# A change to a kernel

A Trainium2 kernel in raw Bass. Each change is traced through the code before it is run; then its result is given, and at the end why.

## The inputs

The reference program's inputs, by name, type and shape:

~~~text
x: float32 [16, 128, 128]
ctx_1024: float32 [16, 77, 128]
g_xattn: float32 [1]
g_ffn: float32 [1]
L0_xattn_Wq: float32 [128, 128]
L0_xattn_Wk: float32 [128, 128]
L0_xattn_Wv: float32 [128, 128]
L0_xattn_gru_wih: float32 [384, 128]
L0_xattn_gru_whh: float32 [384, 128]
L0_xattn_gru_bih: float32 [384]
L0_xattn_gru_bhh: float32 [384]
L0_xattn_slot_norm_w: float32 [128]
L0_xattn_input_norm_w: float32 [128]
L0_ffn_Wg: float32 [128, 8]
L0_ffn_W_in: float32 [8, 128, 512]
L0_ffn_W_out: float32 [8, 256, 128]
~~~

## The kernel

This version passes the check below. Parts that the changes do not touch are left out, as marked.

~~~python
from contextlib import ExitStack
import concourse.bass as bass
from concourse import mybir
F32 = mybir.dt.float32
BF16 = mybir.dt.bfloat16
I32 = mybir.dt.int32
ALU = mybir.AluOpType
ACT = mybir.ActivationFunctionType
AX = mybir.AxisListType
P = 128
D = 128
K = 128
NUM_ITERS = 3
LN_EPS = 1e-5
# ... lines 15 to 17 left out
GB = 4
GN = GB * K
TOPK = 2
def flamingo_block(nc, x, ctx_in, g_xattn, g_ffn, Wq, Wk, Wv, wih, whh, bih, bhh, slot_w, input_w, Wg, W_in, W_out,
                   out):
    B, _, _ = x.shape
    M = ctx_in.shape[1]
    E = Wg.shape[1]
    F = W_out.shape[1]
    G = B // GB
    NS = G * NUM_ITERS
    CAP = -(-TOPK * B * K * 5 // (4 * E))
    CH = CAP // P
    WIN = 2 * CAP
# ... lines 32 to 38 left out
    NCT = [6, 5, 5]
# ... lines 40 to 42 left out
    with ExitStack() as st:
        def sb(name, shape, dt=F32):
            return st.enter_context(nc.sbuf_tensor(name, shape, dt))
# ... lines 46 to 48 left out
        windows = nc.dram_tensor("windows", [E * WIN, ROW], F32, kind="Internal").ap()
        x_tok = sb("x_tok", [P, B, D])
        ctx_tok = sb("ctx_tok", [M, B, D])
        wq_sb = sb("wq_sb", [P, D])
        wk_sb = sb("wk_sb", [P, D])
        wv_sb = sb("wv_sb", [P, D])
        wih_sb = sb("wih_sb", [P, 3, D])
        whh_sb = sb("whh_sb", [P, 3, D])
        wg_sb = sb("wg_sb", [P, E])
        prow = sb("prow", [8, D])
        gts = sb("gts", [P, 2])
        tg = sb("tg", [P, 2])
        win_w = sb("win_w", [P, 2, 2 * F])
        wout_w = sb("wout_w", [P, 2, FC, D])
        ident = sb("ident", [P, P])
# ... lines 64 to 70 left out
        cols = sb("cols", [P, 8])
        hcols = sb("hcols", [P, 6])
        rzb = sb("rzb", [P, 2])
        wvT = sb("wvT", [P, D])
        mT = sb("mT", [P, D])
# ... lines 76 to 82 stand in the diff
        cms = sb("cms", [M, B])
        rstd_c = sb("rstd_c", [M, B])
        st6 = sb("st6", [P, B, 6])
        mv0 = sb("mv0", [P, B, 2])
        vi0 = sb("vi0", [P, B])
# ... lines 88 to 93 stand in the diff
        ssum = sb("ssum", [P, GB])
        sjunk = sb("sjunk", [P, GB, D])
        sms = sb("sms", [P, GB])
        scores = sb("scores", [P, GB, M])
# ... lines 98 to 111 left out
        cand = sb("cand", [P, GN])
        diff = sb("diff", [P, GN])
        gdiff = sb("gdiff", [P, GN])
# ... lines 115 to 123 stand in the diff
        osum = sb("osum", [P, TOPK * E])
        before = sb("before", [P, G + 1, TOPK * E], BF16)
        earg = sb("earg", [P, GB, E])
# ... lines 127 to 129 left out
        nw_i = sb("nw_i", [P, GB], I32)
        nw_y = sb("nw_y", [P, GB])
        nw_t = sb("nw_t", [P, GB])
        prod = sb("prod", [P, GB, TOPK, E])
# ... lines 134 to 156 left out
        bank = [st.enter_context(nc.psum_tensor(f"bank{i}", [P, 512], F32)) for i in range(8)]
        score_ps, turn_ps = bank[0], bank[1]
# ... lines 159 to 161 left out
        names = ("ld_rows ld_wqk ld_wv ld_whh ld_wih ld_wg ld_g consts ident_ok pre_mm pre_act pre_dve cols_ok "
                 "csq_ok csum_ok cms_ok rstdc_ok st0_ok mv0_ok ve0_ok rs0_ok sq0_ok sqe_ok rstd_ready slots0_ok "
                 "hcols_ok biases_ok tg_ok vones_ok "
# ... lines 165 to 171 stand in the diff
        S = {n: sem(n) for n in names}
        ld_share = [sem(f"ld_share{g}") for g in range(G)]
# ... lines 174 to 202 stand in the diff
            sp.wait_ge(S["consts"], 4)
            for e in range(E):
                dst = windows[e * WIN + CAP:(e + 1) * WIN, :].rearrange("(p c) r -> p (c r)", c=CH)
                sp.dma_start(dst, zeros[:]).then_inc(S["zeroed"], 16)
            for g in range(TOPK * G):
                sp.dma_start(shares[g * GN:(g + 1) * GN, :].rearrange("(p c) d -> p (c d)", c=GB),
                             zeros[:, 0:GN]).then_inc(S["prefilled"], 16)
            sp.wait_ge(S["start_ok"], 1)
            sp.wait_ge(S["scattered"], 16 * B * TOPK)
            for e in range(E):
                first = sp.value_load(start[0:1, e:e + 1], min_val=e * WIN, max_val=e * WIN + CAP)
                if e >= 2:
                    sp.wait_ge(S["winT_done"], e - 1)
                    sp.wait_ge(S["gate_ok"], e - 1)
# ... lines 217 to 219 left out
                if e >= 2:
                    sp.wait_ge(S["unit_done"], 2 * FC * (e - 1))
                    sp.dma_start(win_w[:, e % 2, :], W_in[e]).then_inc(S[f"ld_win{e % 2}"], 16)
                    sp.wait_ge(S["outB_done"], e - 1)
                    sp.dma_start(wout_w[:, e % 2], W_out[e].rearrange("(c p) h -> p c h", p=P))\
                        .then_inc(S[f"ld_wout{e % 2}"], 16)
            for k in range(2):
                sp.wait_ge(S[f"shared{k}"], 16 * CH * E // 2)
# ... lines 228 to 233 left out
            for g in range(G):
                sp.wait_ge(S["out_ready"], g + 1)
                sp.dma_start(out[g * GB:(g + 1) * GB].rearrange("b p d -> p b d"),
                             x1[:, g * GB:(g + 1) * GB, :]).then_inc(S["stored"], 16)
            sp.wait_ge(S["stored"], 16 * G)
        @block.gpsimd
        def _(pool):
            pool.memset(neg_half[:], -0.5).then_inc(S["consts"], 1)
            pool.memset(ident[:], 0.0).then_inc(S["ident_ok"], 1)
# ... lines 243 to 248 stand in the diff
                               pattern=[[1, P]], channel_multiplier=-1).then_inc(S["consts"], 1)
            pool.memset(zeros[:], 0.0).then_inc(S["consts"], 1)
# ... lines 251 to 255 left out
                      allow_small_or_imprecise_dtypes=True).then_inc(S["consts"], 1)
            pool.iota(rows_sb[:, :, TOK1], [[P, B]], base=1, channel_multiplier=1,
# ... lines 258 to 279 stand in the diff
                pool.wait_ge(S["rstd_ready"], G + s - 2)
                pool.tensor_scalar(sms[:], ssum[:], 1.0 / D, RMS_EPS, ALU.mult, ALU.add)\
                    .then_inc(S["sms_ready"], 1)
                pool.wait_ge(S["sms_ready"], s - 1)
                pool.wait_ge(S["scores_out"], s)
# ... lines 285 to 290 stand in the diff
                    pool.wait_ge(S["zeroed"], 16 * E)
                for b in range(g * GB, (g + 1) * GB):
                    for k in range(TOPK):
# ... lines 294 to 298 left out
            for e in range(E):
                pool.wait_ge(S["idx_ok"], e + 1)
                if e == 0:
                    pool.wait_ge(S["prefilled"], 16 * TOPK * G)
# ... lines 303 to 309 left out
        def _(act):
            def load_x(g):
                act.dma_start(x_tok[:, g * GB:(g + 1) * GB, :],
                              x[g * GB:(g + 1) * GB].rearrange("b p d -> p b d")).then_inc(ld_x[g], 16)
# ... lines 314 to 326 stand in the diff
                for b in range(g * GB, (g + 1) * GB):
                    act.wait_ge(ld_ctx[0 if b < CT0[1] else 1 if b < CT0[2] else 2], 16)
                    last = nc.scalar.activation(csq[:, b, :], ctx_tok[:, b, :], ACT.Square,
                                                accum_out=csum[:, b:b + 1])
                last.then_inc(S["csum_ok"], 1)
            def take(i):
                what, part, bk, who = jobs[i]
                act.wait_ge(S["pre_mm"], i + 1)
                if what == "ctxT":
                    b0, n = CT0[part], NCT[part]
                    src, dst = bank[bk][:, 0:n * M], ctxT[:, b0:b0 + n, :].rearrange("p b m -> p (b m)")
                elif what == "slots0T":
                    src = bank[bk][:]
                    dst = slotsT[:, part * GB:(part + 1) * GB, :].rearrange("p b k -> p (b k)")
                else:
                    src = bank[bk][:, 0:3 * D]
# ... lines 343 to 358 stand in the diff
                if not isinstance(s, int) or s >= 2:
                    act.wait_ge(S["upd_done"], s - 1)
# ... lines 361 to 374 left out
            def candidate(s):
                act.wait_ge(S["narg_ready"], s + 1)
                if not isinstance(s, int) or s >= 1:
                    act.wait_ge(S["state_ready"], s)
                nc.scalar.activation(cand[:], narg[:], ACT.Tanh, bias=cols[:, 2:3]).then_inc(S["cand_ready"], 1)
            def step(s, g, with_stats=True, with_next=True):
# ... lines 381 to 385 left out
                nc.scalar.activation(updT[:], bank[2][:], ACT.Copy).then_inc(S["updT_out"], 1)
# ... lines 387 to 389 left out
                if not isinstance(s, int) or s >= 1:
                    act.wait_ge(S["rhn_ok"], s)
                nc.scalar.activation(hnb[:], hn_ps[:], ACT.Identity, bias=hcols[:, 5:6], scale=0.5)\
# ... lines 393 to 413 stand in the diff
                last.then_inc(S["rows_ready"], 1)
            def route_exp(g):
# ... lines 416 to 423 stand in the diff
            nc.scalar.activation(tg[:], gts[:], ACT.Tanh).then_inc(S["tg_ok"], 1)
            for s in range(NS - 2):
                step(s, s % G, with_stats=s >= 2)
            step(NS - 2, 2, with_stats=False)
# ... lines 428 to 437 stand in the diff
                if e >= 2:
                    act.wait_ge(S["unit_done"], 2 * FC * (e - 1))
                nc.scalar.activation(winT[:, e % 2, 0:4 * P], bank[4][:], ACT.Copy)
# ... lines 441 to 457 left out
        def _(pe):
            def prepare(i):
                what, part, bk, who = jobs[i]
                for k in range(i):
                    if jobs[k][2] == bk:
                        pe.wait_ge(*taken(k))
                if what == "params":
                    pe.wait_ge(S["ld_rows"], 64)
                    nc.tensor.transpose(bank[bk][:, 0:8], prow[:], ident[0:8, 0:8])
                    pe.wait_ge(S["ld_wqk"], 32)
                    nc.tensor.matmul(bank[bk][:, 256:384], wk_sb[:], wq_sb[:], start=True, stop=True)
                    pe.wait_ge(S["ld_wv"], 16)
                    last = nc.tensor.transpose(bank[bk][:, 128:256], wv_sb[:], ident[:])
                elif what == "ctxT":
                    pe.wait_ge(S["ident_ok"], 2)
                    pe.wait_ge(ld_ctx[part], 16)
                    for n in range(NCT[part]):
                        last = nc.tensor.transpose(bank[bk][:, n * M:(n + 1) * M], ctx_tok[:, CT0[part] + n, :],
                                                   ident[0:M, 0:M])
                elif what == "slots0T":
                    pe.wait_ge(S["slots0_ok"], part + 1)
# ... lines 479 to 484 stand in the diff
                    b0, n = CT0[part], NCT[part]
                    last = nc.tensor.matmul(bank[bk][:, 0:n * M], mT[:],
                                            ctxT[:, b0:b0 + n, :].rearrange("p b m -> p (b m)"),
                                            start=True, stop=True)
                elif what == "v":
                    pe.wait_ge(*taken(job("params", 0)))
                    last_b = part * GB + GB - 1
                    pe.wait_ge(*taken(job("ctxT", 0 if last_b < CT0[1] else 1 if last_b < CT0[2] else 2)))
                    for j in range(GB):
                        last = nc.tensor.matmul(bank[bk][0:M, j * D:(j + 1) * D], ctxT[:, part * GB + j, :], wvT[:],
                                                start=True, stop=True)
                else:
                    pe.wait_ge(S["ld_" + what[:3]], 16)
                    w = {"whhT": whh_sb, "wihT": wih_sb}[what]
                    for c in range(3):
                        last = nc.tensor.transpose(bank[bk][:, c * D:(c + 1) * D], w[:, c, :], ident[:])
                last.then_inc(S["pre_mm"], 1)
            def score(s, g):
                if not isinstance(s, int) or s >= 1:
                    pe.wait_ge(S["scores_out"], s)
                if not isinstance(s, int) or s >= G:
# ... lines 506 to 512 stand in the diff
                pe.wait_ge(S["scores_out"], s + 1)
                if stats_before is not None:
# ... lines 515 to 518 left out
            def turn_state(s, g):
                pe.wait_ge(S["state_ready"], s + 1)
                for j in range(GB):
                    last = nc.tensor.transpose(turn_ps[:, j * D:(j + 1) * D], slotsT[:, g * GB + j, :], ident[:])
                last.then_inc(S["state_turned"], 1)
# ... lines 524 to 550 left out
            def gates_x(s):
                pe.wait_ge(S["updT_out"], s + 1)
                nc.tensor.matmul(hr_ps[:], wihT[:, 0, :], updT[:], start=False, stop=True).then_inc(S["r_gate"], 1)
                nc.tensor.matmul(hz_ps[:], wihT[:, 1, :], updT[:], start=False, stop=True).then_inc(S["z_gate"], 1)
# ... lines 555 to 580 stand in the diff
                for j in range(1, GB):
                    for k in range(j, GB):
                        nc.tensor.matmul(o[:, k * W:(k + 1) * W], ones_b[:], now[:, (j - 1) * W:j * W],
                                         start=False, stop=False, skip_group_check=True)
                nc.tensor.matmul(o, tri[:], now, start=False, stop=True).then_inc(S["rank_done"], 1)
# ... lines 586 to 594 stand in the diff
            def step(s, g, stats_before):
# ... lines 596 to 604 left out
            for s in range(NS - 2):
# ... lines 606 to 628 stand in the diff
            def turn_window(e):
# ... lines 630 to 672 left out
        def _(dve):
            def bc(ap, n):
                return ap.unsqueeze(ap.ndim).to_broadcast(list(ap.shape) + [n])
            nc.vector.memset(before[:, 0, :], 0.0).then_inc(S["before_ok"], 1)
            nc.vector.memset(rows_sb[:, :, D + 1:ROW], 0.0).then_inc(S["vones_ok"], 1)
            nc.vector.memset(v_one[:, :, D:D + 1], 1.0).then_inc(S["vones_ok"], 1)
            def norm_x(g):
                dve.wait_ge(ld_x[g], 16)
                for b in range(g * GB, (g + 1) * GB):
                    last = nc.vector.bn_stats(st6[:, b, :], x_tok[:, b, :])
                last.then_inc(S["st0_ok"], 1)
                dve.wait_ge(S["st0_ok"], g + 1)
                for b in range(g * GB, (g + 1) * GB):
                    last = nc.vector.bn_aggr(mv0[:, b, :], st6[:, b, :])
                last.then_inc(S["mv0_ok"], 1)
                c = slice(g * GB, (g + 1) * GB)
                dve.wait_ge(S["mv0_ok"], g + 1)
                nc.vector.tensor_scalar(ve0[:, c], mv0[:, c, 1], LN_EPS, None, ALU.add).then_inc(S["ve0_ok"], 1)
                dve.wait_ge(S["ve0_ok"], g + 1)
                nc.vector.reciprocal(vi0[:, c], ve0[:, c]).then_inc(S["sq0_ok"], 1)
                dve.wait_ge(S["sq0_ok"], 2 * g + 1)
# ... lines 694 to 703 stand in the diff
                        .then_inc(S["cols_ok"], 1)
                    nc.vector.tensor_scalar(mT[:], bank[bk][:, 256:384], cols[:, 7:8], SCALE, ALU.mult, ALU.mult)\
# ... lines 706 to 735 stand in the diff
                nc.vector.tensor_reduce(nmax_raw[:], turn_ps[0:M, :].rearrange("p (b k) -> p b k", k=K), AX.X,
# ... lines 737 to 742 left out
            def norm_probs(s, g):
                dve.wait_ge(S["exp_done"], s + 1)
                nc.vector.reciprocal(zinv[:], zsum[:]).then_inc(S["zinv_ok"], 1)
                dve.wait_ge(S["zinv_ok"], s + 1)
                nc.vector.tensor_tensor(probs[:, g % 2], probs[:, g % 2], bc(zinv[:], K), ALU.mult)\
                    .then_inc(S["probs_ready"], 1)
            def norm_update(s):
                dve.wait_ge(S["upd_done"], s + 1)
                for h in range(2):
                    src = bank[2 + h][:].rearrange("p (b w) -> p b w", w=256)[:, :, D]
# ... lines 753 to 759 left out
                for h in range(2):
                    src = bank[2 + h][:].rearrange("p (b w) -> p b w", w=256)[:, :, 0:D]
# ... lines 762 to 769 left out
            def cand_arg(s):
# ... lines 771 to 774 left out
                nc.vector.tensor_tensor(narg[:], rhn[:], xn_ps[:], ALU.add).then_inc(S["narg_ready"], 1)
            def new_state(s, g):
                state = slotsT[:, g * GB:(g + 1) * GB, :].rearrange("p b k -> p (b k)")
                dve.wait_ge(S["cand_ready"], s + 1)
                nc.vector.tensor_tensor(diff[:], state, cand[:], ALU.subtract).then_inc(S["diff_ok"], 1)
# ... lines 780 to 784 left out
                nc.vector.scalar_tensor_tensor(state, gdiff[:], 0.5, cand[:], ALU.mult, ALU.add)\
                    .then_inc(S["state_ready"], 1)
# ... lines 787 to 800 left out
            def link(ins):
                n_ft[0] += 1
                ins.then_inc(S["ft"], 1)
                dve.wait_ge(S["ft"], n_ft[0])
            def residual(g):
                c = slice(g * GB, (g + 1) * GB)
                dve.wait_ge(S["state_turned"], NS - G + g + 1)
                dve.wait_ge(S["tg_ok"], 2)
# ... lines 809 to 814 stand in the diff
                link(last)
# ... lines 816 to 856 stand in the diff
                link(nc.vector.tensor_reduce(rk, prod[:], AX.X, ALU.add))
                nc.vector.tensor_scalar(far[:], rk, float(CAP), FAR, ALU.is_ge, ALU.mult)
                nc.vector.tensor_tensor(dest_f[:, :, 0], brow[:, :, 0], rk[:, :, 0], ALU.subtract)
                link(nc.vector.scalar_tensor_tensor(dest_f[:, :, 1], rk[:, :, 1], 1.0, brow[:, :, 1], ALU.add,
                                                    ALU.add))
                nc.vector.tensor_tensor(dest[:, c, :], dest_f[:], far[:], ALU.add)
                dve.wait_ge(S["ex_ok"], g + 1)
                link(nc.vector.tensor_reduce(pz[:], ex[:], AX.X, ALU.add))
# ... lines 865 to 879 stand in the diff
            cand_arg(s - 1)
            norm_update(s)
            scale_scores(s + 1, 3)
            residual(0)
# ... lines 884 to 905 stand in the diff
            nc.vector.tensor_tensor(start[:], first_row[:], start_f[:], ALU.subtract)\
                .then_inc(S["start_ok"], 1)
            def expert_rows(e):
# ... lines 909 to 931 left out
                nc.vector.tensor_tensor(idx[:, e % 2, :], m_t[:], m_z[:], ALU.add).then_inc(S["idx_ok"], 1)
                nc.vector.scalar_tensor_tensor(m_g[:, e % 2, :], m_d[:], tg[:, 1:2], m_i[:], ALU.mult, ALU.mult)\
                    .then_inc(S["gate_ok"], 1)
            def take_out(e, h):
# ... lines 936 to 938 left out
                nc.vector.tensor_tensor(y[:, e % 2, c0:c1, :],
                                        bank[6 + h][:, 0:(c1 - c0) * D].rearrange("p (c d) -> p c d", d=D),
                                        bc(m_g[:, e % 2, c0:c1], D), ALU.mult).then_inc(S["y_ready"], 1)
            for e in range(E):
                expert_rows(e)
                for u in range(2 * FC):
# ... lines 945 to 950 left out
                    nc.vector.tensor_tensor(hid[:, e % 2, f, c0:c1], act_a[:, q % 2, 0:c1 - c0],
                                            bank[2 * (q % 2) + 1][:, 0:c1 - c0], ALU.mult).then_inc(S["hid_done"], 1)
# ... lines 953 to 981 left out
~~~

## The check

Each version is built for the chip and then run in the instruction-level simulator with its race detector on. The run must end, and the outputs must be finite and agree with the reference within bounds. A version can fail by a data race, a semaphore race, a deadlock, NaN or inf, wrong values, a read of memory that it has not written, or a refusal by the build. The simulator fills memory that was never written with NaN and refuses most reads of bytes that still belong to an earlier tile. The race detector takes semaphore waits and drains, with what follows from them, as order. Queue order serves between TensorE's matmuls and transposes, except in the row-tile case below; on another engine it does not order a compute instruction's write after an earlier compute instruction's read, whatever the distance. It also counts as data races, when nothing orders them, two engines on one PSUM bank and 32-partition quadrant, reads included; two matmuls from different row tiles of one tiling mode into one bank and quadrant; and two Pool instructions in which different Q7 cores both read or both write the same 16 partitions, the cores being counted from each operand's start partition. A wait on an engine's compute instruction covers its earlier compute instructions. Most reads of SBUF or PSUM bytes last written under another tensor's name are refused, padding included.

## Change 1, to the kernel above

~~~diff
--- before.py
+++ after.py
@@ -76,7 +76,7 @@
         wihT = sb("wihT", [P, 3, D])
         whhT = sb("whhT", [P, 3, D])
         ctxT = sb("ctxT", [P, B, M])
-        score_w = sb("score_w", [P, B, M])
+        score_w = sb("score_w", [P, B, M + E])
         v_one = sb("v_one", [M, B, D + 1])
         csq = sb("csq", [M, B, D])
         csum = sb("csum", [M, B])
@@ -88,6 +88,7 @@
         ve0 = sb("ve0", [P, B])
         rs0 = sb("rs0", [P, B])
         sq0 = sb("sq0", [P, B])
+        std0 = sb("std0", [P, B])
         slots0 = sb("slots0", [P, B, D])
         slotsT = sb("slotsT", [P, B, K])
         rstd = sb("rstd", [P, B])
@@ -115,9 +116,11 @@
         x1 = sb("x1", [P, B, D])
         rows_sb = sb("rows_sb", [P, B, ROW])
         mv1 = sb("mv1", [P, B, 2])
-        ve1 = sb("ve1", [P, GB])
+        ve1 = sb("ve1", [P, G, GB])
         rs1 = sb("rs1", [P, B])
-        rowsT = sb("rowsT", [P, GN])
+        centre = sb("centre", [P, P])
+        xw = sb("xw", [P, B, E])
+        logit = sb("logit", [P, GB, E])
         srt = sb("srt", [P, GB, E])
         who = sb("who", [P, GB, E], mybir.dt.uint32)
         oh = sb("oh", [P, 2, GB, TOPK, E], BF16)
@@ -165,7 +168,7 @@
                  "upd_done upd_out updT_done updT_out state_turned stats_sum sms_ready scores_done scores_out "
                  "scoresT_done nmaxraw_ok nmax_ready exp_done zinv_ok probs_ready asum_ok ainv_ok hn_done hn_out "
                  "r_gate z_gate n_gate r_done z_done rhn_ok narg_ready cand_ready diff_ok gdiff_ok state_ready "
-                 "x1_ready st1_ok mv1_ok ve1_ok rs1_ok rows_ready rowsT_done rowsT_out lg_done ft earg_ok ex_ok "
+                 "x1_ready st1_ok mv1_ok ve1_ok rs1_ok rows_ready lg_done logit_ok centre_ok wgc_ok std0_ok xw_ok nmr_ok ft earg_ok ex_ok "
                  "oh_ok before_ok rank_out rank_done dest_ok cnt_done start_ok zeroed prefilled scattered "
                  "win_read0 win_read1 winT_done winT_out unit_done gelu_done hid_done outA_done outB_done "
                  "moe idx_ok gate_ok y_ready shared0 shared1 sum_ok out_ready stored ld_win0 ld_win1 ld_wout0 ld_wout1 tf").split()
@@ -174,29 +177,36 @@
         ld_ctx = [sem(f"ld_ctx{c}") for c in range(3)]
         ld_x = [sem(f"ld_x{g}") for g in range(G)]
         block = st.enter_context(nc.Block())
-        jobs = [("ctxT", 0, 1, "act"), ("slots0T", 0, 4, "act"), ("params", 0, 0, "dve"), ("score_w", 0, 5, "dve"),
-                ("ctxT", 1, 2, "act"), ("ctxT", 2, 3, "act"), ("v", 0, 6, "dve"), ("slots0T", 1, 7, "act"),
-                ("whhT", 0, 4, "act"), ("wihT", 0, 5, "act"), ("v", 1, 6, "dve"), ("score_w", 1, 2, "dve"),
-                ("slots0T", 2, 3, "act"), ("v", 2, 7, "dve"), ("score_w", 2, 4, "dve"), ("v", 3, 5, "dve"),
-                ("slots0T", 3, 6, "act")]
-        FIRST = 9
+        jobs = [("ctxT", 0, 1, "act"), ("params", 0, 0, "dve"), ("slots0T", 0, 4, "act"), ("score_w", 0, 5, "dve"),
+                ("ctxT", 1, 2, "act"), ("ctxT", 2, 3, "act"), ("router", 0, 6, "dve"), ("v", 0, 7, "dve"),
+                ("slots0T", 1, 4, "act"), ("whhT", 0, 5, "act"), ("wihT", 0, 6, "act"), ("v", 1, 2, "dve"),
+                ("score_w", 1, 3, "dve"), ("slots0T", 2, 4, "act"), ("v", 2, 7, "dve"), ("score_w", 2, 5, "dve"),
+                ("v", 3, 6, "dve"), ("slots0T", 3, 4, "act")]
+        FIRST = 7
         def taken(i):
             return S["pre_" + jobs[i][3]], sum(j[3] == jobs[i][3] for j in jobs[:i + 1])
         def job(what, part):
             return [j[:2] for j in jobs].index((what, part))
         @block.sync
         def _(sp):
-            for c in range(3):
+            def load_ctx(c):
                 c0, n = CT0[c], NCT[c]
                 sp.dma_start(ctx_tok[:, c0:c0 + n, :], ctx_in[c0:c0 + n].rearrange("b m d -> m b d"))\
                     .then_inc(ld_ctx[c], 16)
-                if c == 0:
-                    sp.dma_start(wk_sb[:], Wk).then_inc(S["ld_wqk"], 16)
-                    sp.dma_start(wq_sb[:], Wq).then_inc(S["ld_wqk"], 16)
-                    sp.dma_start(wv_sb[:], Wv).then_inc(S["ld_wv"], 16)
+            load_ctx(0)
+            sp.dma_start(wk_sb[:], Wk).then_inc(S["ld_wqk"], 16)
+            sp.dma_start(wq_sb[:], Wq).then_inc(S["ld_wqk"], 16)
+            for i, v in enumerate((slot_w, input_w)):
+                sp.dma_start(prow[6 + i:7 + i, :], v.rearrange("(a p) -> a p", a=1)).then_inc(S["ld_rows"], 16)
+            sp.dma_start(wv_sb[:], Wv).then_inc(S["ld_wv"], 16)
+            sp.dma_start(wg_sb[:], Wg).then_inc(S["ld_wg"], 16)
+            load_ctx(1)
+            load_ctx(2)
             sp.dma_start(whh_sb[:], whh.rearrange("(c p) d -> p c d", p=P)).then_inc(S["ld_whh"], 16)
             sp.dma_start(wih_sb[:], wih.rearrange("(c p) d -> p c d", p=P)).then_inc(S["ld_wih"], 16)
-            sp.dma_start(wg_sb[:], Wg).then_inc(S["ld_wg"], 16)
+            for i, v in enumerate((g_xattn, g_ffn)):
+                sp.dma_start(gts[:, i:i + 1], v.rearrange("(a b) -> a b", a=1).to_broadcast([P, 1]))\
+                    .then_inc(S["ld_g"], 16)
             for e in range(2):
                 sp.dma_start(win_w[:, e, :], W_in[e]).then_inc(S[f"ld_win{e}"], 16)
                 sp.dma_start(wout_w[:, e], W_out[e].rearrange("(c p) h -> p c h", p=P)).then_inc(S[f"ld_wout{e}"], 16)
@@ -243,6 +253,8 @@
             pool.wait_ge(S["ident_ok"], 1)
             pool.affine_select(out=ident[:], in_=ident[:], compare_op=ALU.not_equal, fill=1.0, base=0,
                                pattern=[[-1, P]], channel_multiplier=1).then_inc(S["ident_ok"], 1)
+            pool.wait_ge(S["ident_ok"], 2)
+            pool.tensor_scalar(centre[:], ident[:], -1.0 / D, None, ALU.add).then_inc(S["centre_ok"], 1)
             pool.memset(ones_b[:], 1.0).then_inc(S["consts"], 1)
             pool.wait_ge(S["consts"], 2)
             pool.affine_select(out=tri[:], in_=ones_b[:], compare_op=ALU.is_gt, fill=0.0, base=0,
@@ -258,22 +270,31 @@
                       allow_small_or_imprecise_dtypes=True).then_inc(S["consts"], 1)
             def power(dst, src, n, done):
                 pool.tensor_tensor(dst, src, neg_half[0:dst.shape[0], 0:n], ALU.pow).then_inc(done, 1)
-            for g in range(G):
+            def rstd_x(g):
+                pool.wait_ge(S["ve0_ok"], g + 1)
+                power(rs0[:, g * GB:(g + 1) * GB], ve0[:, g * GB:(g + 1) * GB], GB, S["rs0_ok"])
+            def rstd_slots(g):
+                pool.wait_ge(S["sqe_ok"], g + 1)
+                power(rstd[:, g * GB:(g + 1) * GB], sq0[:, g * GB:(g + 1) * GB], GB, S["rstd_ready"])
+            def rstd_ctx(g):
                 c = slice(g * GB, (g + 1) * GB)
-                pool.wait_ge(S["ve0_ok"], g + 1)
-                power(rs0[:, c], ve0[:, c], GB, S["rs0_ok"])
-                pool.wait_ge(S["rs0_ok"], g + 1)
-                for b in range(g * GB, (g + 1) * GB):
-                    last = pool.tensor_scalar(slots0[:, b, :], x_tok[:, b, :], mv0[:, b, 0:1], rs0[:, b:b + 1],
-                                              ALU.subtract, ALU.mult)
-                last.then_inc(S["slots0_ok"], 1)
                 pool.wait_ge(S["csum_ok"], g + 1)
                 pool.tensor_scalar(cms[:, c], csum[:, c], 1.0 / D, RMS_EPS, ALU.mult, ALU.add)\
                     .then_inc(S["cms_ok"], 1)
                 pool.wait_ge(S["cms_ok"], g + 1)
                 power(rstd_c[:, c], cms[:, c], GB, S["rstdc_ok"])
-                pool.wait_ge(S["sqe_ok"], g + 1)
-                power(rstd[:, c], sq0[:, c], GB, S["rstd_ready"])
+            rstd_x(0)
+            rstd_slots(0)
+            rstd_x(1)
+            rstd_ctx(0)
+            rstd_slots(1)
+            rstd_x(2)
+            rstd_ctx(1)
+            rstd_x(3)
+            rstd_slots(2)
+            rstd_ctx(2)
+            rstd_slots(3)
+            rstd_ctx(3)
             def step(s, g):
                 c = slice((g - 2) % G * GB, (g - 2) % G * GB + GB)
                 pool.wait_ge(S["stats_sum"], s - 1)
@@ -285,6 +306,9 @@
                 power(rstd[:, c], sms[:], GB, S["rstd_ready"])
             for s in range(2, NS - 2):
                 step(s, s % G)
+            for g in range(2):
+                pool.wait_ge(S["ve1_ok"], g + 1)
+                power(rs1[:, g * GB:(g + 1) * GB], ve1[:, g, :], GB, S["rs1_ok"])
             def place(g):
                 pool.wait_ge(S["dest_ok"], g + 1)
                 if g == 0:
@@ -314,13 +338,8 @@
             load_x(0)
             for i, v in enumerate((bih, bhh)):
                 act.dma_start(prow[3 * i:3 * i + 3, :], v.rearrange("(c p) -> c p", p=D)).then_inc(S["ld_rows"], 16)
-            for i, v in enumerate((slot_w, input_w)):
-                act.dma_start(prow[6 + i:7 + i, :], v.rearrange("(a p) -> a p", a=1)).then_inc(S["ld_rows"], 16)
             for g in range(1, G):
                 load_x(g)
-            for i, v in enumerate((g_xattn, g_ffn)):
-                act.dma_start(gts[:, i:i + 1], v.rearrange("(a b) -> a b", a=1).to_broadcast([P, 1]))\
-                    .then_inc(S["ld_g"], 16)
             act.wait_ge(S["consts"], 1)
             nc.scalar.activation(tg[:, 0:1], neg_half[:, 0:1], ACT.Exp).then_inc(S["tg_ok"], 1)
             def context_squares(g):
@@ -343,16 +362,11 @@
                     dst = {"whhT": whhT, "wihT": wihT}[what][:].rearrange("p c d -> p (c d)")
                 nc.scalar.activation(dst, src, ACT.Copy).then_inc(S["pre_act"], 1)
             context_squares(0)
-            take(0)
-            take(1)
+            for i in (0, 2, 4, 5):
+                take(i)
             context_squares(1)
-            take(4)
-            take(5)
-            take(7)
-            take(8)
-            take(9)
-            context_squares(2)
-            context_squares(3)
+            for i in (8, 9):
+                take(i)
             def exps(s, g):
                 par = g % 2
                 act.wait_ge(S["nmax_ready"], s + 1)
@@ -393,21 +407,14 @@
                     .then_inc(S["hn_out"], 1)
                 if with_next:
                     exps(s + 1, (g + 1) % G)
-                else:
-                    rows_out(0)
                 act.wait_ge(S["r_gate"], s + 1)
                 nc.scalar.activation(tr[:], hr_ps[:], ACT.Tanh, bias=rzb[:, 0:1], scale=0.5).then_inc(S["r_done"], 1)
                 act.wait_ge(S["z_gate"], s + 1)
                 if not isinstance(s, int) or s >= 1:
                     act.wait_ge(S["gdiff_ok"], s)
                 nc.scalar.activation(tz[:], hz_ps[:], ACT.Tanh, bias=rzb[:, 1:2], scale=0.5).then_inc(S["z_done"], 1)
-            def rows_out(g):
-                act.wait_ge(S["rowsT_done"], g + 1)
-                if g:
-                    act.wait_ge(S["lg_done"], g)
-                nc.scalar.activation(rowsT[:], bank[0][:], ACT.Copy).then_inc(S["rowsT_out"], 1)
             def rows(g):
-                act.wait_ge(S["rs1_ok"], g + 1)
+                act.wait_ge(S["nmr_ok"], g + 1)
                 for b in range(g * GB, (g + 1) * GB):
                     last = nc.scalar.activation(rows_sb[:, b, 0:D], x1[:, b, :], ACT.Identity,
                                                 bias=nmr[:, b:b + 1], scale=rs1[:, b:b + 1])
@@ -416,8 +423,11 @@
                 act.wait_ge(S["earg_ok"], g + 1)
                 nc.scalar.activation(ex[:], earg[:], ACT.Exp).then_inc(S["ex_ok"], 1)
             exps(0, 0)
-            take(12)
-            take(16)
+            take(10)
+            context_squares(2)
+            context_squares(3)
+            take(13)
+            take(17)
             act.wait_ge(S["biases_ok"], 1)
             act.wait_ge(S["ld_g"], 32)
             act.wait_ge(S["tg_ok"], 1)
@@ -428,10 +438,11 @@
             rows(0)
             step(NS - 1, 3, with_stats=False, with_next=False)
             route_exp(0)
+            rows(1)
             candidate(NS - 1)
-            for g in range(1, G):
+            route_exp(1)
+            for g in range(2, G):
                 rows(g)
-                rows_out(g)
                 route_exp(g)
             def turn_out(e):
                 act.wait_ge(S["winT_done"], e + 1)
@@ -479,6 +490,10 @@
                     for j in range(GB):
                         last = nc.tensor.transpose(bank[bk][:, j * K:(j + 1) * K], slots0[:, part * GB + j, :],
                                                    ident[:])
+                elif what == "router":
+                    pe.wait_ge(S["ld_wg"], 16)
+                    pe.wait_ge(S["centre_ok"], 1)
+                    last = nc.tensor.matmul(bank[bk][:, 0:E], centre[:], wg_sb[:], start=True, stop=True)
                 elif what == "score_w":
                     pe.wait_ge(*taken(job("params", 0)))
                     pe.wait_ge(*taken(job("ctxT", part)))
@@ -506,7 +521,7 @@
                     pe.wait_ge(S["state_ready"], s - G + 1)
                 for j in range(GB):
                     b = g * GB + j
-                    last = nc.tensor.matmul(score_ps[:, j * M:(j + 1) * M], slotsT[:, b, :], score_w[:, b, :],
+                    last = nc.tensor.matmul(score_ps[:, j * (M + E):(j + 1) * (M + E)], slotsT[:, b, :], score_w[:, b, :],
                                             start=True, stop=True)
                 last.then_inc(S["scores_done"], 1)
             def turn_scores(s, stats_before):
@@ -555,26 +570,22 @@
                 if not isinstance(s, int) or s >= 1:
                     pe.wait_ge(S["narg_ready"], s)
                 nc.tensor.matmul(xn_ps[:], wihT[:, 2, :], updT[:], start=True, stop=True).then_inc(S["n_gate"], 1)
-            def turn_rows(g):
-                pe.wait_ge(S["rows_ready"], g + 1)
+            def logits(g):
+                pe.wait_ge(S["state_ready"], NS - G + g + 1)
+                pe.wait_ge(S["scores_out"], NS)
                 if g:
-                    pe.wait_ge(S["rowsT_out"], g)
+                    pe.wait_ge(S["logit_ok"], g)
                 for j in range(GB):
-                    last = nc.tensor.transpose(bank[0][:, j * P:(j + 1) * P], rows_sb[:, g * GB + j, 0:D], ident[:])
-                last.then_inc(S["rowsT_done"], 1)
-            def logits(g):
-                pe.wait_ge(S["rowsT_out"], g + 1)
-                if g:
-                    pe.wait_ge(S["rank_out"], g)
-                for j in range(GB):
-                    last = nc.tensor.matmul(bank[3][:, j * E:(j + 1) * E], rowsT[:, j * P:(j + 1) * P], wg_sb[:],
-                                            start=True, stop=True)
+                    last = nc.tensor.matmul(bank[0][:, 384 + j * E:384 + (j + 1) * E], slotsT[:, g * GB + j, :],
+                                            score_w[:, 0, M:M + E], start=True, stop=True)
                 last.then_inc(S["lg_done"], 1)
             def ranks(g):
                 W = TOPK * E
-                o = bank[3][:, 256:256 + GB * W]
+                o = bank[3][:, 0:GB * W]
                 now = oh[:, g % 2].rearrange("p t k e -> p (t k e)")
                 pe.wait_ge(S["before_ok"], g + 1)
+                if g:
+                    pe.wait_ge(S["rank_out"], g)
                 pe.wait_ge(S["oh_ok"], g + 1)
                 nc.tensor.matmul(o, ones_b[:], before[:, g, :].unsqueeze(1).to_broadcast([P, GB, W]),
                                  start=True, stop=False)
@@ -586,9 +597,10 @@
             for i in range(FIRST):
                 prepare(i)
             score(0, 0)
-            prepare(FIRST)
+            for i in range(FIRST, FIRST + 3):
+                prepare(i)
             turn_scores(0, None)
-            for i in range(FIRST + 1, len(jobs)):
+            for i in range(FIRST + 3, len(jobs)):
                 prepare(i)
             pe.wait_ge(*taken(len(jobs) - 1))
             pe.wait_ge(*taken(job("v", 3)))
@@ -606,23 +618,24 @@
                 step(s, s % G, (S["stats_sum"], s - 1) if s >= 2 else None)
             step(NS - 2, 2, (S["x1_ready"], 1))
             s, g = NS - 1, 3
+            logits(0)
             update(s, g)
             turn_state(s - 2, 1)
             turn_update(s)
             gate_hn(s, g)
-            pe.wait_ge(S["ld_wg"], 16)
-            turn_rows(0)
             gates_h(s, g)
-            logits(0)
             gates_x(s)
             ranks(0)
-            for g in range(1, G):
-                if g + 1 < G:
-                    pe.wait_ge(S["x1_ready"], g + 1)
-                    turn_state(NS - G + g + 1, g + 1)
-                turn_rows(g)
-                logits(g)
-                ranks(g)
+            logits(1)
+            pe.wait_ge(S["x1_ready"], 2)
+            turn_state(NS - 2, 2)
+            logits(2)
+            ranks(1)
+            logits(3)
+            pe.wait_ge(S["x1_ready"], 3)
+            turn_state(NS - 1, 3)
+            ranks(2)
+            ranks(3)
             pe.wait_ge(S["before_ok"], G + 1)
             nc.tensor.matmul(bank[7][:, 0:E], ones_b[:], before[:, G, 0:E], start=True, stop=True)\
                 .then_inc(S["cnt_done"], 1)
@@ -694,10 +707,21 @@
                 nc.vector.tensor_tensor(vi0[:, c], vi0[:, c], mv0[:, c, 1], ALU.mult).then_inc(S["sq0_ok"], 1)
                 dve.wait_ge(S["sq0_ok"], 2 * g + 2)
                 nc.vector.tensor_scalar(sq0[:, c], vi0[:, c], RMS_EPS, None, ALU.add).then_inc(S["sqe_ok"], 1)
+            def apply_x(g):
+                dve.wait_ge(S["rs0_ok"], g + 1)
+                for b in range(g * GB, (g + 1) * GB):
+                    last = nc.vector.tensor_scalar(slots0[:, b, :], x_tok[:, b, :], mv0[:, b, 0:1], rs0[:, b:b + 1],
+                                                   ALU.subtract, ALU.mult)
+                last.then_inc(S["slots0_ok"], 1)
+                c = slice(g * GB, (g + 1) * GB)
+                nc.vector.tensor_tensor(std0[:, c], ve0[:, c], rs0[:, c], ALU.mult).then_inc(S["std0_ok"], 1)
             def take(i):
                 what, part, bk, who = jobs[i]
                 dve.wait_ge(S["pre_mm"], i + 1)
-                if what == "params":
+                if what == "router":
+                    nc.vector.tensor_copy(score_w[:, :, M:M + E], bank[bk][:, 0:E].unsqueeze(1)
+                                          .to_broadcast([P, B, E])).then_inc(S["pre_dve"], 1)
+                elif what == "params":
                     nc.vector.tensor_copy(cols[:], bank[bk][:, 0:8]).then_inc(S["cols_ok"], 1)
                     dve.wait_ge(S["cols_ok"], 1)
                     nc.vector.tensor_scalar(wvT[:], bank[bk][:, 128:256], cols[:, 7:8], None, ALU.mult)\
@@ -706,30 +730,25 @@
                         .then_inc(S["pre_dve"], 1)
                 elif what == "score_w":
                     b0, n = CT0[part], NCT[part]
-                    nc.vector.tensor_scalar(score_w[:, b0:b0 + n, :].rearrange("p b m -> p (b m)"),
-                                            bank[bk][:, 0:n * M], cols[:, 6:7], None, ALU.mult)\
-                        .then_inc(S["pre_dve"], 1)
+                    nc.vector.tensor_scalar(score_w[:, b0:b0 + n, 0:M],
+                                            bank[bk][:, 0:n * M].rearrange("p (b m) -> p b m", m=M), cols[:, 6:7],
+                                            None, ALU.mult).then_inc(S["pre_dve"], 1)
                 else:
                     c = slice(part * GB, (part + 1) * GB)
                     dve.wait_ge(S["rstdc_ok"], part + 1)
                     nc.vector.tensor_tensor(v_one[:, c, 0:D], bank[bk][0:M, :].rearrange("p (b d) -> p b d", d=D),
                                             bc(rstd_c[:, c], D), ALU.mult).then_inc(S["pre_dve"], 1)
-            norm_x(0)
-            take(2)
-            take(3)
-            nc.vector.tensor_scalar(hcols[:], cols[:, 0:6], 0.5, None, ALU.mult).then_inc(S["hcols_ok"], 1)
-            norm_x(1)
-            dve.wait_ge(S["hcols_ok"], 1)
-            nc.vector.tensor_tensor(rzb[:], hcols[:, 0:2], hcols[:, 3:5], ALU.add).then_inc(S["biases_ok"], 1)
-            dve.wait_ge(S["rstdc_ok"], 1)
-            take(6)
-            dve.wait_ge(S["vones_ok"], 2)
             def scale_scores(s, g):
                 dve.wait_ge(S["scores_done"], s + 1)
                 dve.wait_ge(S["rstd_ready"], s + 1)
                 if not isinstance(s, int) or s >= 1:
                     dve.wait_ge(S["scoresT_done"], s)
-                nc.vector.tensor_tensor(scores[:], score_ps[:, 0:GB * M].rearrange("p (b m) -> p b m", m=M),
+                src = score_ps[:, 0:GB * (M + E)].rearrange("p (b m) -> p b m", m=M + E)
+                if isinstance(s, int) and s < G:
+                    dve.wait_ge(S["std0_ok"], s + 1)
+                    nc.vector.tensor_tensor(xw[:, g * GB:(g + 1) * GB, :], src[:, :, M:M + E],
+                                            bc(std0[:, g * GB:(g + 1) * GB], E), ALU.mult).then_inc(S["xw_ok"], 1)
+                nc.vector.tensor_tensor(scores[:], src[:, :, 0:M],
                                         bc(rstd[:, g * GB:(g + 1) * GB], M), ALU.mult).then_inc(S["scores_out"], 1)
             def neg_max(s, g):
                 dve.wait_ge(S["scoresT_done"], s + 1)
@@ -809,6 +828,8 @@
                 nc.vector.scalar_tensor_tensor(x1[:, c, :].rearrange("p b d -> p (b d)"), turn_ps[:], tg[:, 0:1],
                                                x_tok[:, c, :].rearrange("p b d -> p (b d)"), ALU.mult, ALU.add)\
                     .then_inc(S["x1_ready"], 1)
+            def moments(g):
+                c = slice(g * GB, (g + 1) * GB)
                 dve.wait_ge(S["x1_ready"], g + 1)
                 for b in range(g * GB, (g + 1) * GB):
                     last = nc.vector.bn_stats(st6[:, b, :], x1[:, b, :])
@@ -816,41 +837,61 @@
                 for b in range(g * GB, (g + 1) * GB):
                     last = nc.vector.bn_aggr(mv1[:, b, :], st6[:, b, :])
                 link(last)
-                link(nc.vector.tensor_scalar(ve1[:], mv1[:, c, 1], LN_EPS, None, ALU.add))
-                link(nc.vector.tensor_scalar(nw_i[:], ve1[:].bitcast(I32), 1, None, ALU.logical_shift_right))
+                nc.vector.tensor_scalar(ve1[:, g, :], mv1[:, c, 1], LN_EPS, None, ALU.add).then_inc(S["ve1_ok"], 1)
+            def rstd_newton(g):
+                dve.wait_ge(S["ve1_ok"], g + 1)
+                v = ve1[:, g, :]
+                link(nc.vector.tensor_scalar(nw_i[:], v.bitcast(I32), 1, None, ALU.logical_shift_right))
                 link(nc.vector.tensor_scalar(nw_y[:].bitcast(I32), nw_i[:], -1.0, float(0x5F3759DF), ALU.mult, ALU.add))
                 for i in range(3):
                     link(nc.vector.tensor_tensor(nw_t[:], nw_y[:], nw_y[:], ALU.mult))
-                    link(nc.vector.scalar_tensor_tensor(nw_t[:], nw_t[:], -0.5, ve1[:], ALU.mult, ALU.mult))
-                    dst = rs1[:, c] if i == 2 else nw_y[:]
-                    link(nc.vector.scalar_tensor_tensor(dst, nw_t[:], 1.5, nw_y[:], ALU.add, ALU.mult))
+                    link(nc.vector.scalar_tensor_tensor(nw_t[:], nw_t[:], -0.5, v, ALU.mult, ALU.mult))
+                    dst = rs1[:, g * GB:(g + 1) * GB] if i == 2 else nw_y[:]
+                    last = nc.vector.scalar_tensor_tensor(dst, nw_t[:], 1.5, nw_y[:], ALU.add, ALU.mult)
+                    if i < 2:
+                        link(last)
+                last.then_inc(S["rs1_ok"], 1)
+            def shift(g):
+                c = slice(g * GB, (g + 1) * GB)
+                dve.wait_ge(S["rs1_ok"], g + 1)
                 nc.vector.scalar_tensor_tensor(nmr[:, c], mv1[:, c, 0], -1.0, rs1[:, c], ALU.mult, ALU.mult)\
-                    .then_inc(S["rs1_ok"], 1)
+                    .then_inc(S["nmr_ok"], 1)
             def choose(g):
                 q = g % 2
                 dve.wait_ge(S["lg_done"], g + 1)
                 dve.wait_ge(S["consts"], 8)
+                dve.wait_ge(S["xw_ok"], g + 1)
+                nc.vector.scalar_tensor_tensor(logit[:], bank[0][:, 384:384 + GB * E]
+                                               .rearrange("p (t e) -> p t e", e=E), tg[:, 0:1],
+                                               xw[:, g * GB:(g + 1) * GB, :], ALU.mult, ALU.add)\
+                    .then_inc(S["logit_ok"], 1)
+                dve.wait_ge(S["logit_ok"], g + 1)
                 for j in range(GB):
-                    last = nc.vector.max(srt[:, j, :], bank[3][:, j * E:(j + 1) * E])
+                    last = nc.vector.max(srt[:, j, :], logit[:, j, :])
                 link(last)
                 for j in range(GB):
-                    last = nc.vector.max_index(who[:, j, :], srt[:, j, :], bank[3][:, j * E:(j + 1) * E])
+                    last = nc.vector.max_index(who[:, j, :], srt[:, j, :], logit[:, j, :])
                 link(last)
                 nc.vector.tensor_tensor(oh[:, q], eid[:].unsqueeze(1).unsqueeze(1).to_broadcast([P, GB, TOPK, E]),
                                         bc(who[:, :, 0:TOPK], E), ALU.is_equal).then_inc(S["oh_ok"], 1)
-                nc.vector.tensor_tensor(earg[:], srt[:], srt[:, :, 0:1].to_broadcast([P, GB, E]), ALU.subtract)\
-                    .then_inc(S["earg_ok"], 1)
+                nc.vector.tensor_tensor(earg[:], srt[:], srt[:, :, 0:1].to_broadcast([P, GB, E]), ALU.subtract)
                 nc.vector.tensor_scalar(brow[:], who[:, :, 0:TOPK], float(WIN), CAP - 1.0, ALU.mult, ALU.add)
                 dve.wait_ge(S["oh_ok"], g + 1)
                 link(nc.vector.tensor_reduce(osum[:], oh[:, q].rearrange("p t k e -> p (k e) t"), AX.X, ALU.add))
                 nc.vector.tensor_tensor(before[:, g + 1, :], before[:, g, :], osum[:], ALU.add)\
                     .then_inc(S["before_ok"], 1)
                 nc.vector.tensor_copy(rows_sb[:, g * GB:(g + 1) * GB, EX1], who[:, :, 1])
+            def scale_logits(g):
+                dve.wait_ge(S["oh_ok"], g + 1)
+                dve.wait_ge(S["rs1_ok"], g + 1)
+                dve.wait_ge(S["before_ok"], g + 2)
+                nc.vector.tensor_tensor(earg[:], earg[:], bc(rs1[:, g * GB:(g + 1) * GB], E), ALU.mult)\
+                    .then_inc(S["earg_ok"], 1)
             def route(g):
                 c = slice(g * GB, (g + 1) * GB)
                 rk = rows_sb[:, c, RK:RK + TOPK]
                 dve.wait_ge(S["rank_done"], g + 1)
-                nc.vector.tensor_tensor(prod[:], oh[:, g % 2], bank[3][:, 256:256 + GB * TOPK * E]
+                nc.vector.tensor_tensor(prod[:], oh[:, g % 2], bank[3][:, 0:GB * TOPK * E]
                                         .rearrange("p (t k e) -> p t k e", k=TOPK, e=E), ALU.mult)\
                     .then_inc(S["rank_out"], 1)
                 dve.wait_ge(S["rank_out"], g + 1)
@@ -865,15 +906,29 @@
                 link(nc.vector.reciprocal(pz[:], pz[:]))
                 nc.vector.tensor_tensor(rows_sb[:, c, PR:PR + TOPK], ex[:, :, 0:TOPK], bc(pz[:], TOPK), ALU.mult)\
                     .then_inc(S["dest_ok"], 1)
+            norm_x(0)
+            norm_x(1)
+            apply_x(0)
+            take(1)
+            take(3)
+            take(6)
+            apply_x(1)
             scale_scores(0, 0)
             norm_x(2)
             neg_max(0, 0)
+            dve.wait_ge(S["vones_ok"], 2)
+            take(7)
             norm_x(3)
-            take(10)
+            apply_x(2)
+            norm_probs(0, 0)
             take(11)
-            norm_probs(0, 0)
-            for i in (13, 14, 15):
+            take(12)
+            nc.vector.tensor_scalar(hcols[:], cols[:, 0:6], 0.5, None, ALU.mult).then_inc(S["hcols_ok"], 1)
+            apply_x(3)
+            for i in (14, 15, 16):
                 take(i)
+            dve.wait_ge(S["hcols_ok"], 1)
+            nc.vector.tensor_tensor(rzb[:], hcols[:, 0:2], hcols[:, 3:5], ALU.add).then_inc(S["biases_ok"], 1)
             for s in range(NS - 2):
                 step(s, s % G)
             s, g = NS - 2, 2
@@ -884,22 +939,39 @@
             neg_max(s + 1, 3)
             new_state(s - 1, 1)
             norm_probs(s + 1, 3)
+            moments(0)
             reset_gate(s)
             s, g = NS - 1, 3
             cand_arg(s - 1)
+            choose(0)
             norm_update(s)
+            residual(1)
+            shift(0)
+            scale_logits(0)
             new_state(s - 1, 2)
-            residual(1)
-            choose(0)
+            moments(1)
             reset_gate(s)
             cand_arg(s)
             route(0)
             new_state(s, 3)
-            for g in range(1, G):
-                choose(g)
-                route(g)
-                if g + 1 < G:
-                    residual(g + 1)
+            shift(1)
+            choose(1)
+            scale_logits(1)
+            residual(2)
+            route(1)
+            moments(2)
+            rstd_newton(2)
+            shift(2)
+            choose(2)
+            scale_logits(2)
+            residual(3)
+            route(2)
+            moments(3)
+            rstd_newton(3)
+            shift(3)
+            choose(3)
+            scale_logits(3)
+            route(3)
             dve.wait_ge(S["cnt_done"], 1)
             link(nc.vector.tensor_copy(cnt[:], bank[7][:, 0:E]))
             link(nc.vector.tensor_scalar(start_f[:], cnt[:], float(CAP), None, ALU.min))
~~~

### Trace

1. The diff, hunk by hunk.
- `score_w` widens to `[P, B, M + E]`. `std0`, `centre`, `xw` and `logit` are added, `ve1` becomes `[P, G, GB]`, `rowsT` goes.
- Semaphores: `rowsT_done rowsT_out` out; `logit_ok centre_ok wgc_ok std0_ok xw_ok nmr_ok` in.
- `jobs` is reordered with a "router" job in bank 6, and `FIRST` becomes 7; SP and ACT loads move.
- Pool makes `centre`, loses the `slots0` normalisation, and gains two `rs1` powers.
- ACT: `rows_out` goes, `rows` waits on `nmr_ok`, and `rows(1)` stands before `candidate(NS - 1)`.
- PE: `turn_rows` goes, logits go to bank 0 columns 384 on, ranks to bank 3 columns 0 on.
- DVE: `apply_x`, `moments`, `rstd_newton`, `shift` and `scale_logits` are split out, and the tail is reordered.

2. Jobs and banks. `prepare(i)` waits for every earlier job on the same bank. Bank 6 holds router (6), wihT (10) and v3 (16); bank 4 holds 2, 8, 13 and 17. ACT takes 0, 2, 4, 5, 8, 9, then after `exps(0, 0)` 10, 13, 17, which are exactly the "act" entries. DVE takes 1, 3, 6, 7, 11, 12, 14, 15, 16, which are the "dve" entries, in order. The `taken` counts therefore match the order of increments.

3. Does the first score read all of `score_w[:, b, :]`? `take(6)` writes columns M to M+E for every b, `take(3)` writes the first six batches' 0:M, and DVE runs 1, 3, 6 before `scale_scores(0, 0)`. PE's wait is among the left-out lines at the top of `score`. The router operand `centre` comes after `ident_ok` 2, and `prepare` waits for `centre_ok` 1 and `ld_wg` 16. `centre` is symmetric, so it serves as its own transpose.

4. Start of DVE against Pool: `norm_x(0)`, `norm_x(1)`, `apply_x(0)` (waits `rs0_ok` 1). Pool's `rstd_x(0)` waits `ve0_ok` 1, given by `norm_x(0)`. Pool's third call `rstd_x(1)` waits `ve0_ok` 2. `rstd_ctx(0)` needs `csum_ok` 1, from ACT's `context_squares(0)`. `rstd_ctx(1)` needs `csum_ok` 2, after ACT `take(5)`, job 5 being a context transpose. `rstd_x(3)` needs `norm_x(3)`, which follows `take(7)` on DVE; that needs `rstdc_ok` 1, already given. `rstd_slots(2)` follows `norm_x(2)`. `rstd_ctx(2)` needs ACT past `exps(0, 0)` and `take(10)`; `exps` needs `nmax_ready` 1, from `neg_max(0, 0)`. No cycle appears here.

5. `xw` and `std0`. `scale_scores` for s < G waits `std0_ok` s+1, which `apply_x` gives before it. Its `xw` read of `score_ps` precedes `scores_out` on the same engine, and a wait on an instruction covers its earlier ones, so PE's next score is ordered.

6. Pool tail: `ve1_ok` 1 and 2 come from `moments(0)` and `moments(1)`. `power` writes `rs1` and increments `rs1_ok` to 1, 2; DVE's `rstd_newton(2)` and `(3)` bring 3, 4 after `shift(1)` waited for 2. The increments are ordered.

7. `earg` without its own increment: it is written, then `scale_logits(g)` waits `before_ok` g+2. The first increment is the memset, and `choose(g)` brings g+2 from an instruction after `earg` on DVE, so the in-place multiply is ordered. `choose(1)` overwrites `earg` after `route(0)` waited `ex_ok` 1. `logit` and `srt` are protected by `link` after `max_index` and by the links of `route`.

8. Banks at the end. `logits(0)` waits `scores_out` NS = 12, so bank 0 has been read for the last score; later `logits(g)` wait `logit_ok` g, the DVE reader. `ranks(0)` writes bank 3 after `turn_update(11)` on PE, whose wait is left out; `ranks(g)` waits `rank_out` g.

9. Now the order of the last iterations across engines, NS = 12, s = 11. DVE printed order: `cand_arg(10)`, `choose(0)`, `norm_update(11)`, `residual(1)`, `shift(0)`, `scale_logits(0)`, `new_state(10, 2)`, `moments(1)`, `reset_gate(11)`, `cand_arg(11)`, `route(0)`, `new_state(11, 3)`, `shift(1)`, `choose(1)`.
`choose(0)` waits `lg_done` 1: PE's `logits(0)` needs `state_ready` 9 and `scores_out` 12, both earlier on DVE. `residual(1)` waits `state_turned` 10, which PE gives after `update(11)` and before `turn_update`. `shift(0)` waits `rs1_ok` 1, from Pool after `moments(0)`. So `nmr_ok` reaches 1 and ACT's `rows(0)` proceeds into `step(11)`.

10. Can DVE reach `route(0)`'s end? It waits `rank_done` 1 and `ex_ok` 1. PE runs `gates_x(11)`, then `ranks(0)`; ACT runs `step(11)`, then `route_exp(0)` on `earg_ok` 1, given by `scale_logits(0)`. Yes.

11. The next ACT calls are `rows(1)`, then `candidate(NS - 1)`. `rows(1)` opens with `act.wait_ge(S["nmr_ok"], g + 1)`, so it needs 2. Who increments `nmr_ok`? Only `shift`, at `.then_inc(S["nmr_ok"], 1)`; the name is new in this diff, so no unchanged line can touch it. `shift(0)` brought 1; the second increment is `shift(1)`.
On DVE `shift(1)` stands after `new_state(s, 3)`, whose first wait is `dve.wait_ge(S["cand_ready"], s + 1)`, value 12. `cand_ready` rises by one in each `candidate(s)`, and the twelfth is `candidate(11)`, behind `rows(1)` on ACT.
So ACT waits for `shift(1)`, DVE for `candidate(11)`, each behind the other's blocked wait. Could Pool or PE release either? Pool supplies only `rs1_ok` 2, which `shift(1)` would consume once reached. PE's `logits(1)` gives `lg_done`. Neither touches `nmr_ok` or `cand_ready`. The cycle holds on every schedule, since both queues are in program order: the Trainium skill's PSUM page says the ScalarE and VectorE queues are strict FIFO.

12. Remaining places, briefly. `rows(g)` for g = 2, 3 would follow `shift(2)` and `shift(3)` without such a crossing, since no candidate follows. PE's `turn_state(11, 3)` needs `state_ready` 12 and so would also stall behind the cycle. `wgc_ok` has no user and harms nothing.

13. Weighing: no earlier race or unwritten read was found in the printed lines, while the crossing of `rows(1)`/`candidate(11)` with `new_state(11)`/`shift(1)` is certain. The forecast is that the run stops with ACT on `nmr_ok` 2 and DVE on `cand_ready` 12: a deadlock.

Verdict before the run: it deadlocks (chance of passing: 3 in 100).

### Result

The version failed with a data race.

~~~text
RaceCondition: Single-core race (core 0)
READ(slotsT) without proper synchronization with prior op WRITE(slotsT) which is Activation instruction #13, but this READ is only synchronized with Activation instructions through #12.
Prior Instruction I-624 : ACT Activation wait:S[pre_mm]>=3 out=[dt.float32@slotsT_set:[[2048, 128], [1, 512]]] in=[dt.float32@bank4_set:[[512, 128], [1, 512]], 0, 1, 0] func=ActivationFunctionType.Copy  update:S[pre_act]++1
Current Instruction I-1141 :  PE Matmult out=[dt.float32@bank0_set:[[512, 128], [1, 85]]] in=[dt.float32@score_w_set:[[1360, 128], [1, 85]], dt.float32@slotsT_set:[[2048, 128], [1, 128]]] start_tensor_calc=True stop_tensor_calc=True tile_size=(128, 128) tile_position=(0, 0) 
~~~

## Trying a fix

The message says that a PE score matmul reads slotsT while ordered only through Activation #12; #13, the copy from bank4 after pre_mm 3, is job 2, ("slots0T", 0). `score(0, 0)` waits for neither operand's copy. Before, `prepare(8)` reused bank 4 and so waited for that copy; with FIRST = 7 bank 4 is reused only after the score. score_w has the same slip: slots0_ok 2 once implied the earlier DVE `take(3)`, and now nothing in jobs 0 to 6 follows `take(3)` or `take(6)`. PE needs pre_act 2 and pre_dve 3, the latter covering both DVE copies. Waits directly before the score keep the new job order. Step 11 separately found a real cycle, nmr_ok 2 against cand_ready 12; running `candidate(NS - 1)` before `rows(1)` breaks it.

~~~diff
--- before.py
+++ after.py
@@ -439,6 +439,6 @@
             step(NS - 1, 3, with_stats=False, with_next=False)
             route_exp(0)
+            candidate(NS - 1)
             rows(1)
-            candidate(NS - 1)
             route_exp(1)
             for g in range(2, G):
@@ -597,4 +597,6 @@
             for i in range(FIRST):
                 prepare(i)
+            pe.wait_ge(*taken(job("slots0T", 0)))
+            pe.wait_ge(*taken(job("router", 0)))
             score(0, 0)
             for i in range(FIRST, FIRST + 3):
~~~

Both copies need only pre_mm 3 and 7, which PE gives before the new waits, so these add no cycle. `candidate(11)` needs narg_ready 12 from `cand_arg(11)`, ahead of `shift(1)` on DVE; `rows(1)` still precedes `route_exp(1)`, so ex_ok 2 still covers its rows. No semaphore count changes and no space is added. The remaining risk is another order that the removed turn_rows and rowsT waits supplied to a left-out line; the printed tail shows none. Chance of passing: 80 in 100.

The patched version failed with a data race.

~~~text
RaceCondition: Single-core race (core 0)
READ(rstd_c) without proper synchronization with prior op WRITE(rstd_c) which is Pool instruction #21, but this READ is only synchronized with Pool instructions through #19.
Prior Instruction I-282 :  PL TensorTensor wait:S[cms_ok]>=1 out=[dt.float32@rstd_c_set:[[16, 77], [1, 4]]] in=[dt.float32@cms_set:[[16, 77], [1, 4]], dt.float32@neg_half_set:[[16, 77], [1, 4]]] op=AluOpType.pow  update:S[rstdc_ok]++1
Current Instruction I-2113 : DVE TensorTensor wait:S[nmaxraw_ok]>=1 out=[dt.float32@nmax_set:[[4, 77], [1, 4]]] in=[dt.float32@nmax_raw_set:[[4, 77], [1, 4]], dt.float32@rstd_c_set:[[16, 77], [1, 4]]] op=AluOpType.mult  update:S[nmax_ready]++1
~~~

### A second try, on top of the first

The slotsT race is gone, but the first patch fell short of another fault, which that race hid. DVE's nmax multiply in `neg_max(0, 0)` reads rstd_c ordered only through Pool #19. Pool #21, the power after cms_ok 1 that raises rstdc_ok, comes from `rstd_ctx(0)`. Before, `dve.wait_ge(S["rstdc_ok"], 1)` and the first "v" take stood ahead of that call. The change removed the bare wait and moved the take, now `take(7)`, below `neg_max(0, 0)`; rstd_ready 1, which `scale_scores(0, 0)` waits for, comes from the earlier `rstd_slots(0)`. The repair can supply rstdc_ok 1 before the read, and putting the wait there keeps the new take order. Later groups are covered: takes 11, 14 and 16 wait for rstdc_ok 2, 3 and 4 before the steps start.

~~~diff
--- before.py
+++ after.py
@@ -918,4 +918,5 @@
             scale_scores(0, 0)
             norm_x(2)
+            dve.wait_ge(S["rstdc_ok"], 1)
             neg_max(0, 0)
             dve.wait_ge(S["vones_ok"], 2)
~~~

The new wait orders the multiply after Pool #21, and ACT's first `exps` inherits that through nmax_ready 1. It adds no cycle: `rstd_ctx(0)` needs csum_ok 1 from `context_squares(0)`, first in ACT's printed order, and on Pool follows `rstd_x(1)`, whose ve0_ok 2 comes from `norm_x(1)`, already behind DVE. No count or space changes. Two faults in the start-up order leave some risk of a third in the reordered tail. Chance of passing: 77 in 100.

The patched version passed the check.

The pass confirms that the three waits and the swap are enough together; the patched version was not run on a chip. They cure both races. The `score_w` wait and the swap were not tested alone. The swap gives up `rows(1)` ahead of the last candidate; moving `shift(1)` before `new_state(s, 3)` would likely keep it. The last forecast's "first in ACT's printed order" is false: loads, a wait for `consts` 1 and an Exp precede `context_squares(0)`.

## Why change 1 failed

The deciding rule is in the check: the race detector takes semaphore waits, with what follows from them, as order between engines. The Trainium skill's architecture page says that engines meet only through semaphores and that unsynced access is a real hazard. The conditional waits of `score` are all off at s = 0, so the first score lived on waits that `prepare` made for other reasons: the reuse of bank 4 and the count of `slots0_ok`.

The second fault falls under the same rule. Pool raises `rstd_ready` and `rstdc_ok` separately, and a wait for the first count of one covers nothing that Pool issues afterwards for the other. Ahead of `neg_max(0, 0)` the old order had two waits for `rstdc_ok` 1, the bare one and the one inside the first "v" take, and its wait for `rstd_ready` 1 covered the write of `rstd_c` too, since Pool then issued that power before the one that raises `rstd_ready`.

A chip could multiply stale `slotsT` or `rstd_c` (not run).

The trace in hindsight. Step 3 went wrong: "PE's wait is among the left-out lines at the top of `score`". No line is left out there: the two conditional waits and the diff's `state_ready` context line run on without a gap. A wait was assumed. Step 2 listed bank reuse but never asked which reuse fell before `FIRST`. Listing the banks of the first nine old jobs (1, 4, 0, 5, 2, 3, 6, 7, 4) and the first seven new ones (1, 0, 4, 5, 2, 3, 6) would have shown that the only repeat was lost.

Step 4 used `rstdc_ok` 1 only to look for a cycle at `take(7)`. It did not ask what the dropped `dve.wait_ge(S["rstdc_ok"], 1)` and the moved first "v" take had guarded ahead of `neg_max(0, 0)`; the second run showed that it was the read of `rstd_c`. Step 13's claim of no earlier race falls with both.

Step 11's cycle stands in the printed code but lies at s = 11, and the race at the first score was reported instead. The patched version puts `candidate(NS - 1)` before `rows(1)` and does not have it; the deadlock itself was not run.

To carry over. When a change reorders or shortens a list of jobs whose waits arise from bank reuse, or drops or moves a wait, list the waits actually issued before each consumer, and check that they reach the producer of every operand it reads.
